# Attention scores as split float32r products, with the SBUF plan reworked to hold the split operands and direct x loads into X1

A Trainium2 kernel in raw Bass, reviewed for correctness before it was run.

## The reference

~~~python
import numpy as np
import jax
import jax.numpy as jnp
def _softmax(x, axis=-1):
    return jax.nn.softmax(x, axis=axis)
def _gelu(x):
    return jax.nn.gelu(x, approximate=True)
def _silu(x):
    return jax.nn.silu(x)
def _sigmoid(x):
    return jax.nn.sigmoid(x)
def _layernorm(x, axis=-1, eps=1e-05):
    m = jnp.mean(x, axis=axis, keepdims=True)
    v = jnp.var(x, axis=axis, keepdims=True)
    return (x - m) / jnp.sqrt(v + eps)
def _scatter_add(tgt, idx, src, axis=0):
    return tgt.at[idx].add(src)
def _segment_sum(src, seg, n):
    return jax.ops.segment_sum(src, seg, n)
kernel_name = 'mk_macaron_d1_jaxref_r2_974712'
def setup_inputs(seed: int=0):
    np.random.seed(seed)
    _w = jnp.asarray
    def _L0_attn_setup():
        import jax, jax.numpy as jnp
        import numpy as np
        B, S, DIM, H = (2, 1024, 512, 16)
        D = DIM // H
        def _xavier(key, shape):
            a = float(np.sqrt(6.0 / (shape[0] + shape[1])))
            return jax.random.uniform(key, shape, minval=-a, maxval=a, dtype=jnp.float32)
        def _split_heads(t):
            b, s, _ = t.shape
            return t.reshape(b, s, H, D).transpose(0, 2, 1, 3).reshape(b * H, s, D)
        key = jax.random.key(seed)
        ks = jax.random.split(key, 8)
        x = jax.random.normal(ks[0], (B, S, DIM), dtype=jnp.float32)
        Wq = _xavier(ks[1], (DIM, DIM))
        Wk = _xavier(ks[2], (DIM, DIM))
        Wv = _xavier(ks[3], (DIM, DIM))
        Wo = _xavier(ks[4], (DIM, DIM))
        bq = jax.random.normal(ks[5], (DIM,), dtype=jnp.float32) * 0.02
        bk = jax.random.normal(ks[6], (DIM,), dtype=jnp.float32) * 0.02
        bv = jax.random.normal(ks[7], (DIM,), dtype=jnp.float32) * 0.02
        bo = jnp.zeros((DIM,), dtype=jnp.float32)
        return {'x': x, 'Wq': Wq, 'bq': bq, 'Wk': Wk, 'bk': bk, 'Wv': Wv, 'bv': bv, 'Wo': Wo, 'bo': bo}
    _L0_attn_in = _L0_attn_setup()
    def _L0_ffn_setup():
        import jax, jax.numpy as jnp
        import numpy as np
        B, S, D, E, H, K = (64, 1024, 512, 32, 2048, 8)
        key = jax.random.key(seed)
        k0, k1, k2, k3 = jax.random.split(key, 4)
        x = jax.random.normal(k0, (B, S, D), jnp.float32)
        gate_w = jax.random.normal(k1, (E, D), jnp.float32) * (1.0 / np.sqrt(D))
        gate_b = jnp.zeros((E,), jnp.float32)
        w1 = jax.random.normal(k2, (E, D + 1, H), jnp.float32) * (1.0 / np.sqrt(D + 1))
        w2 = jax.random.normal(k3, (E, H + 1, D), jnp.float32) * (1.0 / np.sqrt(H + 1))
        return {'x': x, 'gate_w': gate_w, 'gate_b': gate_b, 'w1': w1, 'w2': w2}
    _L0_ffn_in = _L0_ffn_setup()
    _d = {'L0_attn_x': _L0_attn_in['x'], 'L0_attn_Wq': _L0_attn_in['Wq'], 'L0_attn_bq': _L0_attn_in['bq'], 'L0_attn_Wk': _L0_attn_in['Wk'], 'L0_attn_bk': _L0_attn_in['bk'], 'L0_attn_Wv': _L0_attn_in['Wv'], 'L0_attn_bv': _L0_attn_in['bv'], 'L0_attn_Wo': _L0_attn_in['Wo'], 'L0_attn_bo': _L0_attn_in['bo'], 'L0_ffn_gate_w': _L0_ffn_in['gate_w'], 'L0_ffn_gate_b': _L0_ffn_in['gate_b'], 'L0_ffn_w1': _L0_ffn_in['w1'], 'L0_ffn_w2': _L0_ffn_in['w2']}
    _x0 = _d['L0_attn_x']
    _d['L0_attn_x'] = jax.random.normal(jax.random.fold_in(jax.random.key(seed), 1), (8, 1024, 512), dtype=_x0.dtype)
    del _x0
    return _d
def reference(L0_attn_x, L0_attn_Wq, L0_attn_bq, L0_attn_Wk, L0_attn_bk, L0_attn_Wv, L0_attn_bv, L0_attn_Wo, L0_attn_bo, L0_ffn_gate_w, L0_ffn_gate_b, L0_ffn_w1, L0_ffn_w2):
    def _L0_attn_ref(x, Wq, bq, Wk, bk, Wv, bv, Wo, bo):
        import jax, jax.numpy as jnp
        import numpy as np
        B, S, DIM, H = (2, 1024, 512, 16)
        D = DIM // H
        def _xavier(key, shape):
            a = float(np.sqrt(6.0 / (shape[0] + shape[1])))
            return jax.random.uniform(key, shape, minval=-a, maxval=a, dtype=jnp.float32)
        def _split_heads(t):
            b, s, _ = t.shape
            return t.reshape(b, s, H, D).transpose(0, 2, 1, 3).reshape(b * H, s, D)
        b, s, _ = x.shape
        q = _split_heads(x @ Wq.T + bq)
        k = _split_heads(x @ Wk.T + bk)
        v = _split_heads(x @ Wv.T + bv)
        q = jnp.exp(q)
        k = jnp.exp(k)
        kv = jnp.cumsum(k[:, :, :, None] * v[:, :, None, :], axis=1)
        k1 = jnp.cumsum(k, axis=1)
        num = jnp.einsum('zsD,zsDd->zsd', q, kv)
        den = jnp.sum(q * k1, axis=-1, keepdims=True)
        out = num / den
        out = out.reshape(b, H, s, D).transpose(0, 2, 1, 3).reshape(b, s, DIM)
        return out @ Wo.T + bo
    def _L0_ffn_ref(x, gate_w, gate_b, w1, w2):
        import jax, jax.numpy as jnp
        import numpy as np
        B, S, D, E, H, K = (64, 1024, 512, 32, 2048, 8)
        b, s, d = x.shape
        logits = jnp.einsum('bsd,ed->bse', x, gate_w) + gate_b
        probs = jax.nn.softmax(logits, axis=-2)
        vals_t, idx_t = jax.lax.top_k(probs.transpose(0, 2, 1), K)
        vals = vals_t.transpose(0, 2, 1)
        idx = idx_t.transpose(0, 2, 1)
        flat_idx = idx.reshape(b, K * E)
        tok = jnp.take_along_axis(x, flat_idx[:, :, None], axis=1)
        tok = tok.reshape(b, K, E, d)
        merged = jnp.einsum('bked,bke->bed', tok, vals)
        ones = jnp.ones(merged.shape[:-1] + (1,), merged.dtype)
        h = jnp.einsum('bei,eih->beh', jnp.concatenate([merged, ones], -1), w1)
        h = jax.nn.gelu(h, approximate=False)
        o = jnp.einsum('bej,ejo->beo', jnp.concatenate([h, ones], -1), w2)
        out_tok = jnp.einsum('beo,bke->bkeo', o, vals).reshape(b, K * E, d)
        out = jnp.zeros_like(x).at[jnp.arange(b)[:, None], flat_idx].add(out_tok)
        return out
    x = L0_attn_x
    x = x + 0.5 * _L0_ffn_ref(_layernorm(x, axis=-1), L0_ffn_gate_w, L0_ffn_gate_b, L0_ffn_w1, L0_ffn_w2)
    x = x + _L0_attn_ref(_layernorm(x, axis=-1), L0_attn_Wq, L0_attn_bq, L0_attn_Wk, L0_attn_bk, L0_attn_Wv, L0_attn_bv, L0_attn_Wo, L0_attn_bo)
    x = x + 0.5 * _L0_ffn_ref(_layernorm(x, axis=-1), L0_ffn_gate_w, L0_ffn_gate_b, L0_ffn_w1, L0_ffn_w2)
    return x
_drawn_inputs = setup_inputs
def setup_inputs(seed=0):
    import zlib
    import numpy as np
    out = dict(_drawn_inputs(seed))
    spreads = {'L0_attn_bo': (0.0, 0.1), 'L0_ffn_gate_b': (0.0, 2.0)}
    factors = {'L0_attn_bq': 64.0, 'L0_attn_bk': 64.0, 'L0_attn_bv': 2.881}
    for name, (base, spread) in spreads.items():
        noise = np.random.default_rng([zlib.crc32(name.encode()), seed]).standard_normal(out[name].shape)
        drawn = base * np.exp(spread * noise) if base else spread * noise
        out[name] = jnp.asarray(drawn.astype(out[name].dtype))
    for name, factor in factors.items():
        out[name] = (out[name] * factor).astype(out[name].dtype)
    return out
~~~

## The kernel before

This version passed the check below.

~~~python
import concourse.bass as bass
from concourse import mybir
from contextlib import ExitStack
class Queue:
    def __init__(self, sem):
        self.sem, self.count, self.items = sem, 0, []
    def __call__(self, fn, *waits, inc=True):
        if inc:
            self.count += 1
        self.items.append((waits, fn, (self.sem, 1) if inc else None))
        return (self.sem, self.count)
    def dma(self, counter, out, in_, *waits):
        counter[1] += 16
        self.items.append((waits, lambda e: e.dma_start(out, in_), (counter[0], 16)))
        return (counter[0], counter[1])
    def wait(self, *waits):
        self.items.append((waits, None, None))
    def issue(self, eng):
        seen = {}
        for waits, fn, inc in self.items:
            for w in waits:
                if w is not None and seen.get(id(w[0]), 0) < w[1]:
                    eng.wait_ge(w[0], w[1])
                    seen[id(w[0])] = w[1]
            if fn is not None:
                ins = fn(eng)
                if inc is not None:
                    ins.then_inc(inc[0], inc[1])
def macaron_block(nc, x, Wq, bq, Wk, bk, Wv, bv, Wo, bo, gate_w, gate_b, w1, w2, out):
    F = mybir.dt.float32
    R = mybir.dt.float32r
    ALU = mybir.AluOpType
    ACT = mybir.ActivationFunctionType
    AX = mybir.AxisListType
    B, S, D, E, H = 8, 1024, 512, 32, 2048
    NT = B * S // 128
    LOWEST = -3.4028234663852886e38
    EPS = 1e-5
    wl = nc.dram_tensor("wl_scratch", (4, 4, 128, D), F).ap()
    x2d = nc.dram_tensor("x2_scratch", (B, S, D), F).ap()
    xs = x.rearrange("b (c p) d -> (b c) p d", p=128)
    x2s = x2d.rearrange("b (c p) d -> (b c) p d", p=128)
    outs = out.rearrange("b (c p) d -> (b c) p d", p=128)
    ctx = ExitStack()
    with ctx:
        SIZE = 57040
        CUT = 38272
        big = ctx.enter_context(nc.sbuf_tensor("big", [128, CUT], F))
        big2 = ctx.enter_context(nc.sbuf_tensor("big2", [128, SIZE - CUT], F))
        base = nc.sbuf_base - 4 * SIZE
        ps = ctx.enter_context(nc.psum_tensor("ps", [128, 8, 512], F))
        def sem(name):
            return ctx.enter_context(nc.semaphore(name))
        class Area:
            def __init__(self, at):
                self.at = at
            def take(self, n):
                self.at += n
                assert self.at <= CUT or self.at - n >= CUT
                return big[:, self.at - n:self.at] if self.at <= CUT else big2[:, self.at - n - CUT:self.at - CUT]
        a = Area(0)
        ring = [a.take(4096) for _ in range(4)]
        wth_at = a.at
        a.take(8192)
        m_at = a.at
        M = [a.take(2048).rearrange("p (h t) -> p h t", h=2) for _ in range(2)]
        obd_at = a.at
        OBD = a.take(4096).rearrange("p (b n) -> p b n", b=8)
        MG = a.take(1120).rearrange("p (k c) -> p k c", k=4)
        B1, B2 = a.take(512), a.take(512)
        IDN, TRI, MBD = (a.take(128) for _ in range(3))
        tri_at = a.at
        a.take(256)
        SEL = a.take(288)
        GT = a.take(128).rearrange("p (k e) -> p k e", k=4)
        BQ, BK, BV, BO = (a.take(512) for _ in range(4))
        SM = a.take(256)
        xn3_at = a.at
        NX = 12
        XN3 = [a.take(512) for _ in range(NX)]
        XL = [a.take(512) for _ in range(2)]
        XT3 = [a.take(512).rearrange("p (k t) -> p k t", k=4) for _ in range(2)]
        L = a.take(1024)
        MT = a.take(256).rearrange("p (c e) -> p c e", c=8)
        PR3 = a.take(512)
        qb_at = a.at
        QB = a.take(2048).rearrange("p (g r t) -> p g r t", g=4, r=4)
        ST = a.take(2048).rearrange("p (g n) -> p g n", g=4)
        KT, QH, QT, KV, TMP = (a.take(512) for _ in range(5))
        kh_at = a.at
        a.take(1024)
        ath_at = a.at
        a.take(1024)
        assert a.at <= SIZE
        assert xn3_at == CUT
        s = Area(8192)
        PR = s.take(512)
        X1 = [s.take(512) for _ in range(3)]
        X2, XN = s.take(512), s.take(512)
        xt_at = s.at
        s.take(2048)
        Qs = [s.take(512) for _ in range(2)]
        k_at = s.at
        s.take(1024)
        Vs = [s.take(512) for _ in range(2)]
        assert s.at == 16384
        def halves(name, at, n, dt=R):
            return nc.alloc_sbuf_tensor_at(name, [128, n], dt, offset=base + 4 * at)
        WTH = [halves(f"wth{m}", wth_at + 2048 * m, 2048)[:, :].rearrange("p (k n) -> p k n", k=4) for m in range(4)]
        WTL = [halves(f"wtl{m}", 2048 * m, 2048)[:, :].rearrange("p (k n) -> p k n", k=4) for m in range(4)]
        XTH = [halves(f"xth{i}", xt_at + 512 * i, 512)[:, :].rearrange("p (k t) -> p k t", k=4) for i in range(2)]
        XTL = [halves(f"xtl{i}", xt_at + 1024 + 512 * i, 512)[:, :].rearrange("p (k t) -> p k t", k=4)
               for i in range(2)]
        ATH, ATL = (halves(f"at{i}", ath_at + 512 * i, 512)[:, :] for i in range(2))
        Ks = [halves(f"keys{i}", k_at + 512 * i, 512, F)[:, :] for i in range(2)]
        KH, KL = (halves(f"kh{i}", kh_at + 512 * i, 512)[:, :] for i in range(2))
        UPTO, AFTER = (halves(f"tri{i}", tri_at + 128 * i, 128)[:, :] for i in range(2))
        f = Area(xn3_at)
        HG = [f.take(512) for _ in range(2)]
        HT = [f.take(512) for _ in range(2)]
        PT = [f.take(512) for _ in range(2)]
        WLS = [halves(f"wls{i}", f.at + 512 * i, 512)[:, :] for i in range(2)]
        wst = Area(qb_at)
        WST = [wst.take(2048).rearrange("p (k n) -> p k n", k=4) for _ in range(2)]
        GW = WST[0][0:32, 0, :]
        fx = Area(wth_at)
        FX = [fx.take(512) for _ in range(20)]
        XT4 = [big[:, obd_at + 2048 * i:obd_at + 2048 * i + 2048].rearrange("p (k t) -> p k t", k=4) for i in range(2)]
        fx = Area(qb_at)
        FX += [fx.take(512) for _ in range(8)]
        NF = len(FX)
        XLA = [t[:, at:at + 2048].rearrange("p (t d) -> p t d", t=4)
               for t, at in [(big, wth_at + 2048 * i) for i in range(4)] + [(big2, 2048 * i) for i in range(3)]
               + [(big2, qb_at - CUT), (big2, qb_at + 2048 - CUT)]]
        NX4 = len(XLA)
        TILES = [[XLA[n // 4][:, n % 4, :] for n in range(4 * NX4)], XN3]
        ST6 = [SM[:, 8 * i:8 * i + 6] for i in range(4)]
        MV = [SM[:, 32 + 4 * i:34 + 4 * i] for i in range(4)]
        VE = [SM[:, 48 + i:49 + i] for i in range(4)]
        RS = [SM[:, 52 + i:53 + i] for i in range(4)]
        NHALF = SM[:, 56:57]
        GB = SM[:, 57:58]
        T8 = SM[:, 64:72]
        NMX = SM[:, 72:73]
        SUM = SM[:, 73:74]
        RSUM = SM[:, 74:75]
        DEN = SM[:, 80:96]
        RDEN = SM[:, 96:112]
        MVG = [SM[:, 112 + 8 * i:120 + 8 * i].rearrange("p (t m) -> p t m", m=2) for i in range(2)]
        VEG, RSG, NMG = ([SM[:, at + 4 * i:at + 4 + 4 * i] for i in range(2)] for at in (128, 136, 144))
        pe, dve, act, pool = (Queue(sem(n)) for n in ("s_pe", "s_dve", "s_act", "s_pool"))
        sp = Queue(sem("s_sp"))
        def counter(name):
            return [sem(name), 0]
        c_ring = [counter(f"c_ring{i}") for i in range(4)]
        c_x = [counter(f"c_x{i}") for i in range(9)]
        c_x2 = [counter(f"c_x2{i}") for i in range(2)]
        c_fl = [counter(f"c_fl{i}") for i in range(NF)]
        c_fs = [counter(f"c_fs{i}") for i in range(NF)]
        c_wst = [counter(f"c_wst{i}") for i in range(2)]
        c_b1, c_b2, c_bias, c_gb, c_gw = (counter(n) for n in ("c_b1", "c_b2", "c_bias", "c_gb", "c_gw"))
        free = [None] * 8
        def mm(o, l, r, start, stop):
            return lambda e: nc.tensor.matmul(o, l, r, start=start, stop=stop, skip_group_check=True)
        def tr(o, i, n=128):
            return lambda e: nc.tensor.transpose(o, i, IDN[0:n, 0:n])
        def copy_act(o, i):
            return lambda e: nc.scalar.copy(o, i)
        def tt(o, p, q, op):
            return lambda e: nc.vector.tensor_tensor(o, p, q, op)
        def const(o, v):
            return pool(lambda e: nc.gpsimd.memset(o, v), (pool.sem, pool.count))
        const(IDN, 0.0)
        const(TRI, 1.0)
        const(MBD, 0.0)
        const(SEL, 0.0)
        const(NHALF, -0.5)
        const(MG[:, :, 256:280], 0.0)
        def select(t, pattern, cm, base, op, fill):
            return pool(lambda e: nc.gpsimd.affine_select(out=t, in_=t, compare_op=op, fill=fill, base=base,
                                                          pattern=pattern, channel_multiplier=cm),
                        (pool.sem, pool.count))
        t_idn = select(IDN, [[-1, 128]], 1, 0, ALU.not_equal, 1.0)
        select(TRI, [[1, 128]], -1, 0, ALU.is_ge, 0.0)
        for r in range(4):
            t_cst = pool(lambda e, r=r: nc.gpsimd.memset(MBD[32 * r:32 * r + 32, 32 * r:32 * r + 32], 1.0),
                         (pool.sem, pool.count))
        for j in range(4):
            t_cst = select(SEL[:, 0:287], [[-1, 287]], 32, 31 - 1024 * j, ALU.not_equal, 1.0)
        t_tri = act(copy_act(UPTO, TRI), t_cst)
        t_tri = act(lambda e: nc.scalar.activation(AFTER, TRI, ACT.Identity, scale=-1.0, bias=1.0), t_cst)
        ring_tok, ring_free = {}, [None] * 4
        def load_chunk(g, *waits):
            e, part = (g // 4) % E, g % 4
            slot = g % 4
            if part < 2:
                src = w1[e, 0:512, :].rearrange("(p k) n -> p k n", k=4)[:, 2 * part:2 * part + 2, :]
                dst = ring[slot].rearrange("p (k n) -> p k n", k=2)
            else:
                src = w2[e, 0:2048, :].rearrange("(j c i) n -> c j (i n)", j=4, i=4)[:, 2 * part - 4:2 * part - 2, :]
                dst = ring[slot].rearrange("p (j n) -> p j n", j=2)
            ring_tok[g] = sp.dma(c_ring[slot], dst, src, ring_free[slot], *waits)
        ln_n, mv_free = [0], [None] * 4
        def stats(src, src_tok):
            i = ln_n[0] % 4
            ln_n[0] += 1
            t = dve(lambda e: nc.vector.bn_stats(ST6[i], src), src_tok)
            t = dve(lambda e: nc.vector.bn_aggr(MV[i], ST6[i]), t, mv_free[i])
            t = dve(lambda e: nc.vector.tensor_scalar(VE[i], MV[i][:, 1:2], EPS, None, ALU.add), t)
            return i, pool(lambda e: nc.gpsimd.tensor_tensor(RS[i], VE[i], NHALF, ALU.pow), t)
        def apply(stat, src, dst, *waits):
            i, t = stat
            mv_free[i] = dve(lambda e: nc.vector.tensor_scalar(dst, src, MV[i][:, 0:1], RS[i], ALU.subtract, ALU.mult),
                           t, *waits)
            return mv_free[i]
        order = list(range(8))
        def bank(among=range(8)):
            k = next(k for k in order if k in among)
            order.remove(k)
            order.append(k)
            return k
        ANY, NOT_S = (0, 1, 4, 5, 6, 7), (0, 1)
        banks, tbanks = [range(8)], [range(8)]
        xt3_free = [None, None]
        logit_tok = {}
        mt_free = [None]
        l_free = [None] * 4
        xt3_tok = {}
        def gate_transpose(n, src, tok):
            k = bank(tbanks[0])
            for j in range(4):
                t = pe(tr(ps[:, k, 128 * j:128 * j + 128], src[:, 128 * j:128 * j + 128]),
                       tok, free[k], t_idn, inc=j == 3)
            i = n % 2
            free[k] = xt3_tok[n] = act(copy_act(XT3[i], ps[:, k, :].rearrange("p (k t) -> p k t", k=4)),
                                       t, xt3_free[i])
        def gate_logits(n):
            b, c, i = n // 8, n % 8, n % 2
            q = 32 * (b % 4)
            k = bank(banks[0])
            for j in range(4):
                t = pe(mm(ps[q:q + 32, k, 0:128], GT[:, j, :], XT3[i][:, j, :], j == 0, j == 3),
                       xt3_tok[n], free[k], t_gt, inc=j == 3)
            xt3_free[i] = t
            free[k] = logit_tok[n] = act(
                lambda e: nc.scalar.activation(L[q:q + 32, 128 * c:128 * c + 128], ps[q:q + 32, k, 0:128],
                                               ACT.Identity, bias=GB[q:q + 32, :]), t, t_gb, l_free[b % 4])
        def topk(b, m):
            q = 32 * (b % 4)
            R_ = slice(q, q + 32)
            W = M[m][R_, b // 4, :]
            t = dve(lambda e: nc.vector.max(T8[R_, :], L[R_, :]), logit_tok[8 * b + 7])
            t2 = dve(lambda e: nc.vector.match_replace(W, T8[R_, :], L[R_, :], LOWEST), t)
            t = dve(lambda e: nc.vector.tensor_scalar(NMX[R_, :], T8[R_, 0:1], -1.0, None, ALU.mult), t)
            t2 = dve(tt(W, L[R_, :], W, ALU.not_equal), t2)
            return act(lambda e: nc.scalar.activation(L[R_, :], L[R_, :], ACT.Exp, bias=NMX[R_, :],
                                                      accum_out=SUM[R_, :]), t, t2), t2
        def weights(b, m, toks):
            q = 32 * (b % 4)
            R_ = slice(q, q + 32)
            W = M[m][R_, b // 4, :]
            t = dve(lambda e: nc.vector.reciprocal(RSUM[R_, :], SUM[R_, :]), toks[0])
            l_free[b % 4] = t = dve(lambda e: nc.vector.scalar_tensor_tensor(
                out=W, in0=L[R_, :], scalar=RSUM[R_, :], in1=W, op0=ALU.mult, op1=ALU.mult), t, toks[1])
            return t
        def merge_transpose(b, m, tok):
            q = 32 * (b % 4)
            k = bank(banks[0])
            for c in range(8):
                t = pe(lambda e, c=c: nc.tensor.transpose(ps[:, k, 32 * c:32 * c + 32],
                                                          M[m][q:q + 32, b // 4, 128 * c:128 * c + 128],
                                                          IDN[q:q + 32, q:q + 32]), tok, free[k], inc=c == 7)
            free[k] = t = act(copy_act(MT, ps[:, k, 0:256].rearrange("p (c e) -> p c e", c=8)), t, mt_free[0])
            return t
        def merge_tokens(b, m, tok, xn_tok):
            k = bank(banks[0])
            for h in range(2):
                for c in range(4):
                    t = pe(mm(ps[32 * c:32 * c + 32, k, :], MT[:, 4 * h + c, :], TILES[m][(8 * b + 4 * h + c) % len(TILES[m])],
                              h == 0, h == 1), tok, xn_tok, free[k], inc=h == 1 and c == 3)
            mt_free[0] = merged[b + 8 * m] = t
            free[k] = t = act(copy_act(PR3, ps[:, k, :]), t, pr3_free[0])
            return t
        def merge_end(b, tok):
            k = bank(banks[0])
            for j in range(4):
                t = pe(tr(ps[:, k, 128 * j:128 * j + 128], PR3.rearrange("p (c k) -> p k c", k=4)[:, j, :]),
                       tok, free[k], inc=j == 3)
            pr3_free[0] = t
            free[k] = mg_tok[b] = dve(lambda e: nc.vector.tensor_reduce(
                MG[:, :, 0:256].rearrange("p k (e b) -> p k e b", b=8)[:, :, :, b],
                ps[:, k, :].rearrange("p (k q e) -> p k e q", k=4, q=4), AX.X, ALU.add), t, mg_free[0])
        pend = {}
        def gate(b, m, step):
            if step == 0:
                pend[b] = topk(b, m)
            elif step == 1:
                pend[b] = weights(b, m, pend[b])
            elif step == 2:
                pend[b] = merge_transpose(b, m, pend[b])
            elif step == 3:
                pend[b] = merge_tokens(b, m, pend[b], xn_tok[8 * b + 7])
            elif step == 4:
                merge_end(b, pend[b])
        merged = {}
        pr3_free = [None]
        mg_tok, mg_free = {}, [None]
        t_gw = sp.dma(c_gw, GW, gate_w)
        for r in range(4):
            t_gb = sp.dma(c_gb, GB[32 * r:32 * r + 32, :], gate_b.rearrange("(e a) -> e a", a=1))
        xl_tok, xl_free = {}, [None] * 4
        def load_x(g, *waits):
            xl_tok[g] = sp.dma(c_x[g % NX4], XLA[g % NX4], xs[4 * g:4 * g + 4].rearrange("t p d -> p t d"), *waits)
        for g in range(7):
            load_x(g)
        k = bank()
        for j in range(4):
            t = pe(lambda e, j=j, k=k: nc.tensor.transpose(ps[:, k, 32 * j:32 * j + 32], GW[:, 128 * j:128 * j + 128],
                                                      IDN[0:32, 0:32]), t_gw, t_idn, inc=j == 3)
        free[k] = t_gt = act(copy_act(GT, ps[:, k, 0:128].rearrange("p (k e) -> p k e", k=4)), t)
        for g in range(7, NX4):
            load_x(g, t_gt)
        xn_tok, stat = {}, {}
        NG = NT // 4
        rs_tok, nm_tok, norm_tok, xt4_tok, xt4_free = {}, {}, {}, {}, [None] * 2
        def stats4(g):
            i = g % 2
            ts = []
            for j in range(4):
                ts.append(dve(lambda e, j=j: nc.vector.bn_stats(ST6[j], XLA[g % NX4][:, j, :]), xl_tok[g]))
            for j in range(4):
                t = dve(lambda e, j=j: nc.vector.bn_aggr(MVG[i][:, j, :], ST6[j]), ts[j])
            t = dve(lambda e: nc.vector.tensor_scalar(VEG[i], MVG[i][:, :, 1], EPS, None, ALU.add), t)
            rs_tok[g] = pool(lambda e: nc.gpsimd.tensor_tensor(RSG[i], VEG[i], NHALF.broadcast_to([128, 4]), ALU.pow),
                             t, nm_tok.get(g - 2), norm_tok.get(g - 2))
        def norm_mean(g):
            i = g % 2
            nm_tok[g] = dve(lambda e: nc.vector.scalar_tensor_tensor(
                out=NMG[i], in0=MVG[i][:, :, 0], scalar=-1.0, in1=RSG[i], op0=ALU.mult, op1=ALU.mult), rs_tok[g],
                norm_tok.get(g - 2))
        def norm(g, j):
            i = g % 2
            norm_tok[g] = xn_tok[4 * g + j] = act(lambda e: nc.scalar.activation(
                XLA[g % NX4][:, j, :], XLA[g % NX4][:, j, :], ACT.Identity, bias=NMG[i][:, j:j + 1],
                scale=RSG[i][:, j:j + 1]), nm_tok[g])
        def transposed(g, j):
            i, n = g % 2, 4 * g + j
            k = bank()
            for m in range(4):
                t = pe(tr(ps[:, k, 128 * m:128 * m + 128], XLA[g % NX4][:, j, 128 * m:128 * m + 128]),
                       xn_tok[n], free[k], t_idn, inc=m == 3)
            dst = XT4[i][:, :, 128 * j:128 * j + 128]
            src = ps[:, k, :].rearrange("p (k t) -> p k t", k=4)
            if j == 3 or (j == 1 and g % 2 == 0):
                free[k] = xt4_tok[n] = dve(lambda e: nc.vector.tensor_copy(dst, src), t, xt4_free[i])
            else:
                free[k] = xt4_tok[n] = act(copy_act(dst, src), t, xt4_free[i])
        def logits4(g):
            b, i = g // 2, g % 2
            q = 32 * (b % 4)
            k = bank()
            for j in range(4):
                t = pe(mm(ps[q:q + 32, k, :], GT[:, j, :], XT4[i][:, j, :], j == 0, j == 3),
                       xt4_tok[4 * g + 2], xt4_tok[4 * g + 3], free[k], t_gt, inc=j == 3)
            xt4_free[i] = t
            free[k] = logit_tok[4 * g + 3] = act(
                lambda e: nc.scalar.activation(L[q:q + 32, 512 * i:512 * i + 512], ps[q:q + 32, k, :],
                                               ACT.Identity, bias=GB[q:q + 32, :]), t, t_gb, l_free[b % 4])
        def batch(g, after):
            b = (g - after) // 2
            return [b] if (g - after) % 2 == 0 and 0 <= b < B else []
        for g in range(-2, NG + 5):
            if 0 <= g + 1 < NG:
                norm_mean(g + 1)
            if g + 2 < NG:
                stats4(g + 2)
            for b in batch(g, 4):
                pend[b] = weights(b, 0, pend[b])
            for b in batch(g, 6):
                merge_end(b, pend[b])
            for j in range(4):
                if 0 <= g < NG:
                    transposed(g, j)
                if 0 <= g + 1 < NG:
                    norm(g + 1, j)
            if 0 <= g - 1 < NG:
                logits4(g - 1)
            for b in batch(g, 4):
                pend[b] = merge_transpose(b, 0, pend[b])
            for b in batch(g, 5):
                pend[b] = merge_tokens(b, 0, pend[b], xn_tok[8 * b + 7])
                for n in (2 * b + NX4, 2 * b + 1 + NX4):
                    if n < NG:
                        load_x(n, merged[b])
            for b in batch(g, 3):
                pend[b] = topk(b, 0)
            if g in (7, 9, 11, 13):
                load_chunk((g - 7) // 2)
        t_obd0 = pool(lambda e: nc.gpsimd.memset(big[:, obd_at:obd_at + 4096], 0.0), xt4_free[0], xt4_free[1])
        def experts(first, extra):
            hb, tb, pb = {}, {}, {}
            h_tok, hg_tok, ht_tok, pt_tok, hgf, htf, ptf = {}, {}, {}, {}, [None] * 2, [None] * 2, [None] * 2
            o_last = None
            for e in range(E + 1):
                if e < E:
                    g = first + 4 * e
                    i = e % 2
                    k = i
                    for j in range(4):
                        r = 32 * j + e
                        pe(mm(ps[32 * j:32 * j + 32, k, :], IDN[:, r:r + 1].broadcast_to([128, 32]), B1,
                              True, False), free[k], t_b1, mg_tok[7], inc=False)
                    for kt in range(4):
                        v = ring[(g + kt // 2) % 4].rearrange("p (k n) -> p k n", k=2)
                        for j in range(4):
                            t = pe(mm(ps[32 * j:32 * j + 32, k, :], MG[:, kt, 8 * e:8 * e + 32],
                                      v[:, kt % 2, 512 * j:512 * j + 512], False, kt == 3),
                                   ring_tok[g + kt // 2], inc=kt % 2 == 1 and j == 3)
                        if kt % 2 == 1:
                            slot = (g + kt // 2) % 4
                            ring_free[slot] = t
                            if g + kt // 2 + 4 < first + 128:
                                load_chunk(g + kt // 2 + 4)
                    mg_free[0] = t
                    free[k] = t = act(lambda q, i=i, k=k: nc.scalar.activation(HG[i], ps[:, k, :], ACT.Gelu),
                                      t, hgf[i])
                    hg_tok[e] = t
                if e >= 1:
                    p = e - 1
                    i = p % 2
                    for half in range(2):
                        off = 128 * half + 31 - p
                        t = pe(mm(ps[:, 6 + half, :], SEL[:, off:off + 128], PT[i], p == 0, p == E - 1),
                               pt_tok[p], free[6 + half], t_cst)
                    ptf[i] = o_last = t
                if e < E:
                    i = e % 2
                    k = 2 + i
                    for q in range(4):
                        t = pe(tr(ps[:, k, 128 * q:128 * q + 128],
                                  HG[i].rearrange("p (c t) -> p t c", t=4)[:, q, :]),
                               hg_tok[e], free[k], inc=q == 3)
                    hgf[i] = t
                    free[k] = t = dve(lambda q, i=i, k=k: nc.vector.tensor_copy(HT[i], ps[:, k, :]), t, htf[i])
                    k = 4 + i
                    for j in range(4):
                        v = ring[(g + 2 + j // 2) % 4].rearrange("p (j i n) -> p j i n", j=2, i=4)
                        for q in range(4):
                            t2 = pe(mm(ps[32 * q:32 * q + 32, k, :], HT[i][:, 128 * q + 32 * j:128 * q + 32 * j + 32],
                                       v[:, j % 2, q, :], j == 0, j == 3),
                                    t, free[k], ring_tok[g + 2 + j // 2], inc=j % 2 == 1 and q == 3)
                        if j % 2 == 1:
                            slot = (g + 2 + j // 2) % 4
                            ring_free[slot] = t2
                            if g + 2 + j // 2 + 4 < first + 128:
                                load_chunk(g + 2 + j // 2 + 4)
                    htf[i] = t2
                    free[k] = pt_tok[e] = act(copy_act(PT[i], ps[:, k, :]), t2, ptf[i])
                    extra(e)
            toks = []
            for b in range(B):
                q = 32 * (b % 4)
                R = slice(q, q + 32)
                toks.append(dve(tt(OBD[R, b, :], ps[R, 6 + b // 4, :], B2[R, :], ALU.add), o_last, t_b2, t_obd0,
                                obd_free[0]))
            free[6] = free[7] = toks[-1]
            return toks
        obd_free = [None]
        for j in range(4):
            t_b1 = sp.dma(c_b1, B1[32 * j:32 * j + 32, :], w1[:, 512, 512 * j:512 * j + 512])
            t_b2 = sp.dma(c_b2, B2[32 * j:32 * j + 32, :], w2[:, 2048, :])
        for t_, s_ in ((BQ, bq), (BK, bk), (BV, bv), (BO, bo)):
            t_bias = sp.dma(c_bias, t_, s_.partition_broadcast(128))
        wl_tok, wls_free = [None], [None] * 2
        c_wls = [counter(f"c_wls{i}") for i in range(2)]
        c_wl = counter("c_wl")
        wst_free = [t_gt, None]
        wst_tok = {}
        def prepare(e):
            if e % 6 == 0 and e < 24:
                m = e // 6
                wst_tok[m] = act.dma(c_wst[m % 2], WST[m % 2],
                                     (Wq, Wk, Wv, Wo)[m].rearrange("(o p) i -> p o i", p=128), wst_free[m % 2])
            m, kt = e // 6, e % 6 - 1
            if 0 <= kt < 4 and m < 4:
                k = 6 - 6 + 2 + (e + 1) % 2
                for o in range(4):
                    t = pe(tr(ps[:, k, 128 * o:128 * o + 128], WST[m % 2][:, o, 128 * kt:128 * kt + 128]),
                           wst_tok[m], free[k], inc=o == 3)
                wst_free[m % 2] = t
                t = act(copy_act(WTH[m][:, kt, :], ps[:, k, :]), t, xl_free[3])
                i = (4 * m + kt) % 2
                free[k] = t = dve(tt(WLS[i], ps[:, k, :], WTH[m][:, kt, :].bitcast(F), ALU.subtract), t, wls_free[i])
                wl_tok[0] = wls_free[i] = act.dma(c_wls[i], wl[m, kt], WLS[i].bitcast(F), t)
        o_tok = experts(0, prepare)
        for m in range(4):
            t_w = sp.dma(c_wl, WTL[m].bitcast(F), wl[m].rearrange("k p n -> p k n"),
                         wls_free[0], wls_free[1], ring_free[0], ring_free[1])
        fl_tok, fs_tok = {}, {}
        def load_f(n, *waits, on=sp):
            fl_tok[n] = on.dma(c_fl[n % NF], FX[n % NF], x2s[n], fs_tok.get(n - NF), x2_tok[NT - 1], *waits)
        x1_tok, x1b_tok, x2_tok, xnt_tok, xt_tok = {}, {}, {}, {}, {}
        q_tok, k_tok, v_tok = {}, {}, {}
        x1_free, x2_free, xnf, xtf = [None] * 3, [None] * 2, [None], [None] * 2
        xl_free = [None] * 2
        kf, vf = [[], []], [[], []]
        once = {n_: None for n_ in ("KT", "QH", "QT", "QB", "AT", "KV", "TMP", "KH", "ST")}
        kv_tok = pr_tok = None
        z_qb = pool(lambda e: nc.gpsimd.memset(QB, 0.0), wst_free[0], wst_free[1])
        def residual(n):
            b, c = n // 8, n % 8
            k = bank(ANY)
            t = pe(mm(ps[:, k, :], M[0][:, b // 4, 128 * c:128 * c + 128], OBD[:, b, :], True, True),
                   free[k], o_tok[b], o_tok[7])
            obd_free[0] = t
            i, j = n % 3, n % 2
            free[k] = xl_free[j] = x1_tok[n] = dve(
                lambda e: nc.vector.scalar_tensor_tensor(out=X1[i], in0=ps[:, k, :], scalar=0.5, in1=XL[j],
                                                         op0=ALU.mult, op1=ALU.add),
                t, xl_tok[NT + n], x1_free[i], ring_free[2], ring_free[3])
            stat[n] = stats(X1[i], x1_tok[n])
        def x_apply(n):
            i = n % 3
            xnt_tok[n] = apply(stat[n], X1[i], XN, xnf[0])
            x1b_tok[n] = pool(lambda e: nc.gpsimd.tensor_tensor(X1[i], X1[i], BO, ALU.add), xnt_tok[n], t_bias)
        def load_x1(n):
            i = n % 2
            xl_tok[NT + n] = sp.dma(c_x[i], XL[i], xs[n], xl_free[i])
        def x_transpose(n):
            k, i = bank(NOT_S), n % 2
            for j in range(4):
                t = pe(tr(ps[:, k, 128 * j:128 * j + 128], XN[:, 128 * j:128 * j + 128]),
                       xnt_tok[n], free[k], inc=j == 3)
            xnf[0] = t
            v = ps[:, k, :].rearrange("p (k t) -> p k t", k=4)
            t = act(copy_act(XTH[i], v), t, xtf[i])
            free[k] = xt_tok[n] = dve(tt(XTL[i], v, XTH[i].bitcast(F), ALU.subtract), t)
        def project(n, w, dst, bias, exp, waits):
            k, i = bank(NOT_S if w == 2 else ANY), n % 2
            for j in range(4):
                pe(mm(ps[:, k, :], XTH[i][:, j, :], WTH[w][:, j, :], j == 0, False), xt_tok[n], free[k], t_w, inc=False)
                pe(mm(ps[:, k, :], XTH[i][:, j, :], WTL[w][:, j, :], False, False), inc=False)
                t = pe(mm(ps[:, k, :], XTL[i][:, j, :], WTH[w][:, j, :], False, j == 3), inc=j == 3)
            if w == 2:
                xtf[i] = t
            free[k] = t = dve(tt(dst, ps[:, k, :], bias, ALU.add), t, t_bias, *waits)
            if exp:
                t = act(lambda e: nc.scalar.activation(dst, dst, ACT.Exp), t)
            return t
        def h4(t):
            return t.rearrange("p (g n) -> p g n", g=4)
        for n in range(2):
            load_x1(n)
        banks[0], tbanks[0] = ANY, NOT_S
        for n in range(-3, NT + 6):
            live = 0 <= n < NT
            nxt = 0 <= n + 1 < NT
            if live:
                b, c, i = n // 8, n % 8, n % 2
                if c < 7:
                    pe(mm(ps[:, 2, :], AFTER, KH, False, False), pr_tok, inc=False)
                    once["KH"] = pe(mm(ps[:, 2, :], AFTER, KL, False, False))
            if 0 <= n + 2 < NT:
                residual(n + 2)
                if n + 4 < NT:
                    load_x1(n + 4)
            if live:
                k = bank(ANY)
                for g in range(4):
                    t = pe(tr(ps[:, k, 128 * g:128 * g + 128], Ks[i][:, 128 * g:128 * g + 128]), free[k], k_tok[n],
                           inc=g == 3)
                free[k] = kt_tok = act(copy_act(KT, ps[:, k, :]), t, once["KT"])
                k = bank(ANY)
                for g in range(4):
                    t = pe(tr(ps[:, k, 128 * g:128 * g + 128], QH[:, 128 * g:128 * g + 128]), free[k], qh_tok,
                           inc=g == 3)
                once["QH"] = t
                for r in range(4):
                    R_ = slice(32 * r, 32 * r + 32)
                    tq = act(copy_act(QB[R_, :, r, :], ps[R_, k, :].rearrange("p (g t) -> p g t", g=4)),
                             t, once["QB"], z_qb)
                free[k] = qt_tok = act(copy_act(QT, ps[:, k, :]), t, once["QT"])
            if nxt:
                q_tok[n + 1] = project(n + 1, 0, Qs[(n + 1) % 2], BQ, True, [])
            if 0 <= n + 2 < NT:
                x_apply(n + 2)
            if n >= 1 and n - 1 < NT:
                xn_tok[n - 1] = apply(x2_stat, X2, XN3[(n - 1) % NX], merged.get(8 + (n - 1 - NX) // 8 if n > NX else None))
                x2_free[1] = xn_tok[n - 1]
            if nxt:
                j = (n + 1) % 2
                k_tok[n + 1] = project(n + 1, 1, Ks[j], BK, True, kf[j])
                t = act(copy_act(KH, Ks[j]), k_tok[n + 1], once["KH"])
                kh_tok = pool(lambda e, j=j: nc.gpsimd.tensor_tensor(KL, Ks[j], KH.bitcast(F), ALU.subtract),
                              t, once["KH"])
                kf[j] = [kh_tok]
            if 0 <= n + 2 < NT:
                x_transpose(n + 2)
            if 1 <= n <= NT:
                gate_transpose(n - 1, XN3[(n - 1) % NX], xn_tok[n - 1])
            if live:
                s_tok = []
                for g in range(4):
                    s_tok.append(pe(mm(ps[:, 4 + g, :], h4(KT)[:, g, :], QB[:, g, :, :], True, True),
                                    free[4 + g], kt_tok, tq))
                once["KT"] = once["QB"] = s_tok[3]
                for g in range(4):
                    free[4 + g] = st_tok = dve(tt(h4(ST[:, g, :]), h4(ps[:, 4 + g, :]),
                                                  TRI.unsqueeze(1).broadcast_to([128, 4, 128]), ALU.mult),
                                               s_tok[g], once["ST"])
            if nxt:
                v_tok[n + 1] = project(n + 1, 2, Vs[(n + 1) % 2], BV, False, vf[(n + 1) % 2])
            if live:
                for g in range(4):
                    if c:
                        ti = pe(mm(ps[:, 3, 128 * g:128 * g + 128], h4(KV)[:, g, :], h4(QT)[:, g, :], True, False),
                                free[3], kv_tok, qt_tok, inc=g == 3)
                    for r in range(4):
                        o = ps[32 * r:32 * r + 32, 3, 128 * g:128 * g + 128]
                        t = pe(mm(o, Vs[i][:, 128 * g + 32 * r:128 * g + 32 * r + 32],
                                  ST[:, g, 128 * r:128 * r + 128], c == 0, True), free[3], st_tok, v_tok[n],
                               inc=g == 3 and r == 3)
                once["ST"] = once["QT"] = t
                if c:
                    once["KV"] = ti
                t = act(copy_act(ATH, ps[:, 3, :]), t, once["AT"])
                free[3] = at_tok = dve(tt(ATL, ps[:, 3, :], ATH.bitcast(F), ALU.subtract), t)
            if nxt:
                j, first = (n + 1) % 2, (n + 1) % 8 == 0
                pe(mm(ps[:, 2, :], UPTO, KH, first, False), kh_tok, t_tri, pr_tok, inc=False)
                once["KH"] = t = pe(mm(ps[:, 2, :], UPTO, KL, False, False))
                pr_tok = t = dve(tt(PR, ps[:, 2, :], Qs[j], ALU.mult), t, q_tok[n + 1])
                t = dve(lambda e: nc.vector.tensor_reduce(DEN, PR.rearrange("p (h d) -> p h d", h=16),
                                                          AX.X, ALU.add), t)
                t = dve(lambda e: nc.vector.reciprocal(RDEN, DEN), t)
                qh_tok = dve(tt(QH.rearrange("p (h d) -> p h d", h=16), Qs[j].rearrange("p (h d) -> p h d", h=16),
                                RDEN.unsqueeze(2).broadcast_to([128, 16, 32]), ALU.mult), t, once["QH"])
            if live and c < 7:
                k = bank(ANY)
                for g in range(4):
                    t = pe(mm(ps[:, k, 128 * g:128 * g + 128], Ks[i][:, 128 * g:128 * g + 128],
                              Vs[i][:, 128 * g:128 * g + 128], True, True), free[k], inc=g == 3)
                dst = KV if c == 0 else TMP
                free[k] = kv_tok = dve(tt(h4(dst), h4(ps[:, k, :]), MBD.unsqueeze(1).broadcast_to([128, 4, 128]),
                                          ALU.mult), t, once["KV"], once["TMP"])
                if c:
                    kv_tok = once["TMP"] = pool(lambda e: nc.gpsimd.tensor_tensor(KV, KV, TMP, ALU.add), kv_tok)
            if live:
                t = (pe.sem, pe.count)
                kf[i] = kf[i] + [t]
                vf[i] = [t]
            if live:
                k = bank(ANY)
                for g in range(4):
                    pe(mm(ps[:, k, :], h4(ATH)[:, g, :], WTH[3][:, g, :], g == 0, False), free[k], at_tok, inc=False)
                    pe(mm(ps[:, k, :], h4(ATH)[:, g, :], WTL[3][:, g, :], False, False), inc=False)
                    t = pe(mm(ps[:, k, :], h4(ATL)[:, g, :], WTH[3][:, g, :], False, g == 3), inc=g == 3)
                once["AT"] = t
                j = n % 3
                free[k] = x1_free[j] = t = dve(tt(X2, ps[:, k, :], X1[j], ALU.add), t, x1b_tok[n], x2_free[0], x2_free[1])
                x2_free[0] = x2_tok[n] = sp.dma(c_x2[i], x2s[n], X2, t)
                x2_stat = stats(X2, t)
            if 1 <= n <= NT:
                gate_logits(n - 1)
            if n >= 9:
                gate((n - 9) // 8, 1, (n - 9) % 8)
            if n == NT - 2:
                load_chunk(128, (pe.sem, pe.count))
            if n == NT:
                att = [(pe.sem, pe.count), (dve.sem, dve.count), (pool.sem, pool.count), (act.sem, act.count)]
                for g in range(129, 132):
                    load_chunk(g, x2_free[0], *att)
                for m in range(NF):
                    load_f(m, *att)
        o_tok = experts(128, lambda e: None)
        for n in range(NT):
            b, c, i = n // 8, n % 8, n % NF
            k = n % 6
            t = pe(mm(ps[:, k, :], M[1][:, b // 4, 128 * c:128 * c + 128], OBD[:, b, :], True, True),
                   free[k], o_tok[b], o_tok[7])
            free[k] = t = dve(lambda e, i=i, k=k: nc.vector.scalar_tensor_tensor(
                out=FX[i], in0=ps[:, k, :], scalar=0.5, in1=FX[i], op0=ALU.mult, op1=ALU.add), t, fl_tok[n])
            fs_tok[n] = sp.dma(c_fs[i], outs[n], FX[i], t)
            if n >= 4 and n - 4 + NF < NT:
                load_f(n - 4 + NF, on=act)
        sp.wait(*[fs_tok[n] for n in range(NT - NF, NT)])
        block = ctx.enter_context(nc.Block())
        @block.sync
        def _(eng):
            sp.issue(eng)
        @block.gpsimd
        def _(eng):
            pool.issue(eng)
        @block.scalar
        def _(eng):
            act.issue(eng)
        @block.vector
        def _(eng):
            dve.issue(eng)
        @block.tensor
        def _(eng):
            pe.issue(eng)
_INS = ["x", "Wq", "bq", "Wk", "bk", "Wv", "bv", "Wo", "bo"]
_FFN = ["gate_w", "gate_b", "w1", "w2"]
def kernel(**inputs):
    import numpy as _np
    import concourse.bacc as _bacc
    from concourse import mybir as _mybir
    from concourse.bass_utils import run_bass_kernel_spmd as _run
    nc = _bacc.Bacc("TRN2", target_bir_lowering=False, num_devices=1, dynamic_dma_scratch_size=1024)
    arrays, args = {}, []
    for name in ["L0_attn_" + n for n in _INS] + ["L0_ffn_" + n for n in _FFN]:
        a = _np.ascontiguousarray(inputs[name])
        arrays[f"in_{name}"] = a
        args.append(nc.dram_tensor(f"in_{name}", a.shape, _mybir.dt.from_np(a.dtype), kind="ExternalInput").ap())
    out = nc.dram_tensor("out_x", (8, 1024, 512), _mybir.dt.float32, kind="ExternalOutput").ap()
    macaron_block(nc, *args, out)
    r = _run(nc, [arrays], core_ids=[0])
    return r.results[0]["out_x"]
~~~

## The change

The causal score product K·Qᵀ was one full fp32 matmul per head group. It now uses three float32r matmuls, with the transposed keys and the block-diagonal queries each split into a rounded high part and a residual low part. Room for the extra operands comes from normalising q in place, sharing PR with TMP, dropping XL by loading x straight into a four-deep X1, and placing the key halves over B1/B2. The two expert biases are reloaded before the second feed-forward pass.

~~~diff
--- before.py
+++ after.py
@@ -66,8 +66,9 @@
         M = [a.take(2048).rearrange("p (h t) -> p h t", h=2) for _ in range(2)]
         obd_at = a.at
         OBD = a.take(4096).rearrange("p (b n) -> p b n", b=8)
         MG = a.take(1120).rearrange("p (k c) -> p k c", k=4)
+        b_at = a.at
         B1, B2 = a.take(512), a.take(512)
         IDN, TRI, MBD = (a.take(128) for _ in range(3))
         tri_at = a.at
         a.take(256)
@@ -77,26 +78,27 @@
         SM = a.take(256)
         xn3_at = a.at
         NX = 12
         XN3 = [a.take(512) for _ in range(NX)]
-        XL = [a.take(512) for _ in range(2)]
         XT3 = [a.take(512).rearrange("p (k t) -> p k t", k=4) for _ in range(2)]
         L = a.take(1024)
         MT = a.take(256).rearrange("p (c e) -> p c e", c=8)
         PR3 = a.take(512)
         qb_at = a.at
-        QB = a.take(2048).rearrange("p (g r t) -> p g r t", g=4, r=4)
+        a.take(2048)
         ST = a.take(2048).rearrange("p (g n) -> p g n", g=4)
-        KT, QH, QT, KV, TMP = (a.take(512) for _ in range(5))
+        qbl_at = a.at
+        a.take(2048)
+        QT, KV, TMP = (a.take(512) for _ in range(3))
+        PR = TMP
         kh_at = a.at
         a.take(1024)
         ath_at = a.at
         a.take(1024)
         assert a.at <= SIZE
         assert xn3_at == CUT
         s = Area(8192)
-        PR = s.take(512)
-        X1 = [s.take(512) for _ in range(3)]
+        X1 = [s.take(512) for _ in range(4)]
         X2, XN = s.take(512), s.take(512)
         xt_at = s.at
         s.take(2048)
         Qs = [s.take(512) for _ in range(2)]
@@ -110,8 +112,11 @@
         WTL = [halves(f"wtl{m}", 2048 * m, 2048)[:, :].rearrange("p (k n) -> p k n", k=4) for m in range(4)]
         XTH = [halves(f"xth{i}", xt_at + 512 * i, 512)[:, :].rearrange("p (k t) -> p k t", k=4) for i in range(2)]
         XTL = [halves(f"xtl{i}", xt_at + 1024 + 512 * i, 512)[:, :].rearrange("p (k t) -> p k t", k=4)
                for i in range(2)]
+        QBH, QBL = (halves(f"qb{i}", at, 2048)[:, :].rearrange("p (g r t) -> p g r t", g=4, r=4)
+                    for i, at in enumerate((qb_at, qbl_at)))
+        KTH, KTL = (halves(f"kt{i}", b_at + 512 * i, 512)[:, :] for i in range(2))
         ATH, ATL = (halves(f"at{i}", ath_at + 512 * i, 512)[:, :] for i in range(2))
         Ks = [halves(f"keys{i}", k_at + 512 * i, 512, F)[:, :] for i in range(2)]
         KH, KL = (halves(f"kh{i}", kh_at + 512 * i, 512)[:, :] for i in range(2))
         UPTO, AFTER = (halves(f"tri{i}", tri_at + 128 * i, 128)[:, :] for i in range(2))
@@ -465,11 +470,14 @@
                                 obd_free[0]))
             free[6] = free[7] = toks[-1]
             return toks
         obd_free = [None]
-        for j in range(4):
-            t_b1 = sp.dma(c_b1, B1[32 * j:32 * j + 32, :], w1[:, 512, 512 * j:512 * j + 512])
-            t_b2 = sp.dma(c_b2, B2[32 * j:32 * j + 32, :], w2[:, 2048, :])
+        def load_biases(*waits):
+            for j in range(4):
+                t = sp.dma(c_b1, B1[32 * j:32 * j + 32, :], w1[:, 512, 512 * j:512 * j + 512], *waits)
+                t2 = sp.dma(c_b2, B2[32 * j:32 * j + 32, :], w2[:, 2048, :], *waits)
+            return t, t2
+        t_b1, t_b2 = load_biases()
         for t_, s_ in ((BQ, bq), (BK, bk), (BV, bv), (BO, bo)):
             t_bias = sp.dma(c_bias, t_, s_.partition_broadcast(128))
         wl_tok, wls_free = [None], [None] * 2
         c_wls = [counter(f"c_wls{i}") for i in range(2)]
@@ -500,33 +508,32 @@
         def load_f(n, *waits, on=sp):
             fl_tok[n] = on.dma(c_fl[n % NF], FX[n % NF], x2s[n], fs_tok.get(n - NF), x2_tok[NT - 1], *waits)
         x1_tok, x1b_tok, x2_tok, xnt_tok, xt_tok = {}, {}, {}, {}, {}
         q_tok, k_tok, v_tok = {}, {}, {}
-        x1_free, x2_free, xnf, xtf = [None] * 3, [None] * 2, [None], [None] * 2
-        xl_free = [None] * 2
+        x1_free, x2_free, xnf, xtf = [None] * 4, [None] * 2, [None], [None] * 2
         kf, vf = [[], []], [[], []]
-        once = {n_: None for n_ in ("KT", "QH", "QT", "QB", "AT", "KV", "TMP", "KH", "ST")}
+        once = {n_: None for n_ in ("KT", "QT", "QB", "AT", "KV", "TMP", "KH", "ST")}
         kv_tok = pr_tok = None
-        z_qb = pool(lambda e: nc.gpsimd.memset(QB, 0.0), wst_free[0], wst_free[1])
+        pool(lambda e: nc.gpsimd.memset(QBL.bitcast(F), 0.0))
+        z_qb = pool(lambda e: nc.gpsimd.memset(QBH.bitcast(F), 0.0), wst_free[0], wst_free[1])
         def residual(n):
             b, c = n // 8, n % 8
             k = bank(ANY)
             t = pe(mm(ps[:, k, :], M[0][:, b // 4, 128 * c:128 * c + 128], OBD[:, b, :], True, True),
                    free[k], o_tok[b], o_tok[7])
             obd_free[0] = t
-            i, j = n % 3, n % 2
-            free[k] = xl_free[j] = x1_tok[n] = dve(
-                lambda e: nc.vector.scalar_tensor_tensor(out=X1[i], in0=ps[:, k, :], scalar=0.5, in1=XL[j],
-                                                         op0=ALU.mult, op1=ALU.add),
-                t, xl_tok[NT + n], x1_free[i], ring_free[2], ring_free[3])
+            i = n % 4
+            free[k] = x1_tok[n] = dve(
+                lambda e: nc.vector.scalar_tensor_tensor(out=X1[i], in0=ps[:, k, :], scalar=0.5, in1=X1[i],
+                                                         op0=ALU.mult, op1=ALU.add), t, xl_tok[NT + n])
             stat[n] = stats(X1[i], x1_tok[n])
         def x_apply(n):
-            i = n % 3
+            i = n % 4
             xnt_tok[n] = apply(stat[n], X1[i], XN, xnf[0])
             x1b_tok[n] = pool(lambda e: nc.gpsimd.tensor_tensor(X1[i], X1[i], BO, ALU.add), xnt_tok[n], t_bias)
         def load_x1(n):
-            i = n % 2
-            xl_tok[NT + n] = sp.dma(c_x[i], XL[i], xs[n], xl_free[i])
+            i = n % 4
+            xl_tok[NT + n] = sp.dma(c_x[i], X1[i], xs[n], x1_free[i], ring_free[2], ring_free[3])
         def x_transpose(n):
             k, i = bank(NOT_S), n % 2
             for j in range(4):
                 t = pe(tr(ps[:, k, 128 * j:128 * j + 128], XN[:, 128 * j:128 * j + 128]),
@@ -548,9 +555,9 @@
                 t = act(lambda e: nc.scalar.activation(dst, dst, ACT.Exp), t)
             return t
         def h4(t):
             return t.rearrange("p (g n) -> p g n", g=4)
-        for n in range(2):
+        for n in range(4):
             load_x1(n)
         banks[0], tbanks[0] = ANY, NOT_S
         for n in range(-3, NT + 6):
             live = 0 <= n < NT
@@ -561,26 +568,28 @@
                     pe(mm(ps[:, 2, :], AFTER, KH, False, False), pr_tok, inc=False)
                     once["KH"] = pe(mm(ps[:, 2, :], AFTER, KL, False, False))
             if 0 <= n + 2 < NT:
                 residual(n + 2)
-                if n + 4 < NT:
-                    load_x1(n + 4)
+            if 4 <= n + 3 < NT:
+                load_x1(n + 3)
             if live:
                 k = bank(ANY)
                 for g in range(4):
                     t = pe(tr(ps[:, k, 128 * g:128 * g + 128], Ks[i][:, 128 * g:128 * g + 128]), free[k], k_tok[n],
                            inc=g == 3)
-                free[k] = kt_tok = act(copy_act(KT, ps[:, k, :]), t, once["KT"])
+                t = act(copy_act(KTH, ps[:, k, :]), t, once["KT"])
+                free[k] = kt_tok = dve(tt(KTL, ps[:, k, :], KTH.bitcast(F), ALU.subtract), t, once["KT"])
                 k = bank(ANY)
                 for g in range(4):
-                    t = pe(tr(ps[:, k, 128 * g:128 * g + 128], QH[:, 128 * g:128 * g + 128]), free[k], qh_tok,
+                    t = pe(tr(ps[:, k, 128 * g:128 * g + 128], Qs[i][:, 128 * g:128 * g + 128]), free[k], qh_tok,
                            inc=g == 3)
-                once["QH"] = t
+                qt_tok = act(copy_act(QT, ps[:, k, :]), t, once["QT"])
                 for r in range(4):
                     R_ = slice(32 * r, 32 * r + 32)
-                    tq = act(copy_act(QB[R_, :, r, :], ps[R_, k, :].rearrange("p (g t) -> p g t", g=4)),
-                             t, once["QB"], z_qb)
-                free[k] = qt_tok = act(copy_act(QT, ps[:, k, :]), t, once["QT"])
+                    v = ps[R_, k, :].rearrange("p (g t) -> p g t", g=4)
+                    tq = act(copy_act(QBH[R_, :, r, :], v), t, once["QB"], z_qb)
+                    tql = dve(tt(QBL[R_, :, r, :], v, QBH[R_, :, r, :].bitcast(F), ALU.subtract), tq, once["QB"])
+                free[k] = tql
             if nxt:
                 q_tok[n + 1] = project(n + 1, 0, Qs[(n + 1) % 2], BQ, True, [])
             if 0 <= n + 2 < NT:
                 x_apply(n + 2)
@@ -600,10 +609,12 @@
                 gate_transpose(n - 1, XN3[(n - 1) % NX], xn_tok[n - 1])
             if live:
                 s_tok = []
                 for g in range(4):
-                    s_tok.append(pe(mm(ps[:, 4 + g, :], h4(KT)[:, g, :], QB[:, g, :, :], True, True),
-                                    free[4 + g], kt_tok, tq))
+                    pe(mm(ps[:, 4 + g, :], h4(KTH)[:, g, :], QBH[:, g, :, :], True, False),
+                       free[4 + g], kt_tok, tq, inc=False)
+                    pe(mm(ps[:, 4 + g, :], h4(KTH)[:, g, :], QBL[:, g, :, :], False, False), tql, inc=False)
+                    s_tok.append(pe(mm(ps[:, 4 + g, :], h4(KTL)[:, g, :], QBH[:, g, :, :], False, True)))
                 once["KT"] = once["QB"] = s_tok[3]
                 for g in range(4):
                     free[4 + g] = st_tok = dve(tt(h4(ST[:, g, :]), h4(ps[:, 4 + g, :]),
                                                   TRI.unsqueeze(1).broadcast_to([128, 4, 128]), ALU.mult),
@@ -628,14 +639,14 @@
             if nxt:
                 j, first = (n + 1) % 2, (n + 1) % 8 == 0
                 pe(mm(ps[:, 2, :], UPTO, KH, first, False), kh_tok, t_tri, pr_tok, inc=False)
                 once["KH"] = t = pe(mm(ps[:, 2, :], UPTO, KL, False, False))
-                pr_tok = t = dve(tt(PR, ps[:, 2, :], Qs[j], ALU.mult), t, q_tok[n + 1])
+                pr_tok = t = dve(tt(PR, ps[:, 2, :], Qs[j], ALU.mult), t, q_tok[n + 1], once["TMP"])
                 t = dve(lambda e: nc.vector.tensor_reduce(DEN, PR.rearrange("p (h d) -> p h d", h=16),
                                                           AX.X, ALU.add), t)
                 t = dve(lambda e: nc.vector.reciprocal(RDEN, DEN), t)
-                qh_tok = dve(tt(QH.rearrange("p (h d) -> p h d", h=16), Qs[j].rearrange("p (h d) -> p h d", h=16),
-                                RDEN.unsqueeze(2).broadcast_to([128, 16, 32]), ALU.mult), t, once["QH"])
+                qh_tok = dve(tt(Qs[j].rearrange("p (h d) -> p h d", h=16), Qs[j].rearrange("p (h d) -> p h d", h=16),
+                                RDEN.unsqueeze(2).broadcast_to([128, 16, 32]), ALU.mult), t)
             if live and c < 7:
                 k = bank(ANY)
                 for g in range(4):
                     t = pe(mm(ps[:, k, 128 * g:128 * g + 128], Ks[i][:, 128 * g:128 * g + 128],
@@ -655,9 +666,9 @@
                     pe(mm(ps[:, k, :], h4(ATH)[:, g, :], WTH[3][:, g, :], g == 0, False), free[k], at_tok, inc=False)
                     pe(mm(ps[:, k, :], h4(ATH)[:, g, :], WTL[3][:, g, :], False, False), inc=False)
                     t = pe(mm(ps[:, k, :], h4(ATL)[:, g, :], WTH[3][:, g, :], False, g == 3), inc=g == 3)
                 once["AT"] = t
-                j = n % 3
+                j = n % 4
                 free[k] = x1_free[j] = t = dve(tt(X2, ps[:, k, :], X1[j], ALU.add), t, x1b_tok[n], x2_free[0], x2_free[1])
                 x2_free[0] = x2_tok[n] = sp.dma(c_x2[i], x2s[n], X2, t)
                 x2_stat = stats(X2, t)
             if 1 <= n <= NT:
@@ -667,9 +678,11 @@
             if n == NT - 2:
                 load_chunk(128, (pe.sem, pe.count))
             if n == NT:
                 att = [(pe.sem, pe.count), (dve.sem, dve.count), (pool.sem, pool.count), (act.sem, act.count)]
-                for g in range(129, 132):
+                load_chunk(129, x2_free[0], *att)
+                t_b1, t_b2 = load_biases(*att)
+                for g in range(130, 132):
                     load_chunk(g, x2_free[0], *att)
                 for m in range(NF):
                     load_f(m, *att)
         o_tok = experts(128, lambda e: None)
~~~

## The check

The check is the build for the chip, then a run in the instruction-level simulator with its race detector on. The run must end, and the outputs must be finite and agree with the reference within bounds. The ways it can end:

A. it passes
B. a data race: two accesses to the same memory (SBUF, PSUM or DRAM) that nothing orders, a PSUM bank conflict among them
C. a semaphore race: a wait that different increments can meet, or an increment or clear that is not ordered with a wait and can change what the wait sees
D. deadlock or hang: instructions wait on each other for ever, whether the build finds the cycle, the simulator stops, or the run times out
E. NaN or inf turns up in an output or on the way
F. wrong values: finite, but they differ from the reference by more than the check allows
G. a read of memory that was never written or still holds another tile's data, or an access out of bounds
H. the build refuses the kernel: no space, an operand or instruction that the hardware rules do not allow, or a check of the builder such as low-precision accumulation
I. the chip stops the program with an error

## The review, before the run

**Layout.** `xn3_at` is still 38272, so the CUT assertion holds.
- XN3 ends at 44416, XT3 at 45440, L at 46464, MT at 46720 and PR3 at 47232, which is `qb_at`.
- QBH ends at 49280, ST at 51328, QBL at 53376, and QT/KV/TMP at 54912. The KH and AT pairs end at 56960, under 57040.
- XLA[7..8], WST and FX[20..27] cover `qb_at`..+4096, which is exactly QBH and ST. QBL overlaps none of them, so its memset without waits is safe.
- The `s` area still ends at 16384, because four X1 replace PR plus three X1.

**X1 ring.** At trip n, `load_x1(n + 3)` waits on `x1_free[(n+3)%4]`, which tile n-1 set in the previous trip.
- That DVE op itself waited on `x1b_tok`, so the Pool add is covered.
- Tiles 0..3 load before the loop behind `ring_free[2], ring_free[3]`; trips 1..60 load tiles 4..63. `residual(n + 2)` always finds its load already queued.
- `c_x[0..3]` each stand at 32 after phase one. Every later load is issued only after the earlier one was consumed, so one DMA is in flight per semaphore.

**KTH/KTL over B1/B2.** The first ACT write follows a PE transpose that comes after every B1 matmul in PE order. B2's last reader is DVE, well before the first KTL write.
- `load_biases(*att)` at n == NT waits on the PE, DVE, Pool and ACT counts, after the last score matmuls at n = 63.
- `c_b1` and `c_b2` go from 64 to 128. `experts` reads `t_b1`/`t_b2` through its closure, so the second pass waits for 128.

**KTH/KTL reuse.** KTL waits on the ACT copy, and PE waits on `kt_tok`, which covers both halves. The next writes wait on `once["KT"]`, the last score matmul.

**QBH/QBL.** `z_qb` counts both memsets. ACT waits on it, and DVE and PE inherit that order through `tq` and `tql`. The next trip's writes wait on `once["QB"]`. `free[k] = tql` follows the QT copy, all four QBH copies and all four subtractions.

**PR = TMP.** The PR write now waits on `once["TMP"]`, the Pool read. The later TMP write follows `reciprocal`, which waited for the reduce that reads PR. At n = 63, c is 7, so no TMP write occurs.

**In-place q.** PR reads Qs[j] before the normalising multiply, on the same engine with waits between. The PE transpose waits on `qh_tok`. The next `project` into that buffer waits on a later PE token, so the transpose has finished. No later reader needs unnormalised q.

**Deadlock.** Every wait names a token made earlier in emission order, so no cycle exists.

**Numerics.** High·high, high·low and low·high are summed in one fp32 PSUM group. Only low·low is dropped, as in the existing projections. Off-diagonal blocks are zero in both halves.

**Least trust: the QBH/QBL loop.** ACT copies quadrant r+1 of a bank while DVE subtracts from quadrant r of the same bank, with nothing ordering the two. Both are reads at disjoint partitions. The Trainium skill's PSUM page puts collisions per bank and 32-partition quadrant, and reports different quadrants of one bank running clean. The QT copy reads all four quadrants, but it precedes the first `tq`. A detector that worked by whole bank would object.

**Second doubt: builder rules.** `memset(QBH.bitcast(F), 0.0)` writes float32 into storage that a float32r matmul reads. Zero is exact under any rounding. WTL is already filled through a float32 view by DMA and accepted, though a compute producer doing this is new. Score shapes match the earlier version: [128,128] stationary, [128,4,128] moving, [128,512] out.

Chances: A 76%, B 9%, C 1%, D 1%, E 1%, F 4%, G 1%, H 6%, I 1%.

Forecast: A.

## The result

The version passed the check.

## Why

The run passed. It decides the whole, but no run isolates one ordering. What follows is read from the code, and every slip named is not run.

**X1 as load target.** Trip n queues tile n+3 into slot (n+3)%4, the slot of tile n-1. `load_x1` waits on `x1_free[i]`, set in the trip before by the DVE add into X2. That add also waits on `x1b_tok[n]`, so the Pool add of BO is covered. The first four loads wait on `ring_free[2], ring_free[3]`, because X1 lies inside ring slot 2. That wait used to sit on the DVE write. Leaving it there alone would have let the DMA overwrite weights still being read.

**KTH/KTL over B1/B2.** The second pass needs the biases again. `t_b1, t_b2 = load_biases(*att)` waits for all four compute queues. Each counter goes from 64 to 128, four DMAs of 16 per load. `experts` reads both names from the enclosing function, so its second call waits for 128. Had the new tokens stayed local to a nested function, the second pass would have waited for 64, already reached, and could have read key halves as biases.

**QBH/QBL.** `once["QB"]` is the last of the twelve score matmuls, and both the ACT copies and the DVE subtractions wait on it. The first matmul waits on `kt_tok, tq` and the second on `tql`. `kt_tok` is now the DVE token for KTL, which itself follows the ACT copy of KTH. Keeping the ACT token there would have left the read of KTL without its direct wait. `free[k] = tql` releases the bank after the last reader, because the last `tql` waits on the last `tq`, and the QT copy now precedes all four copies on ACT.

**Same bank, two engines.** ACT may copy quadrant r+1 while DVE reads quadrant r. These are reads on disjoint partitions. The Trainium skill's PSUM page places collisions per bank and 32-partition quadrant. Leaving the QT copy last, as before, with the subtractions now interleaved, would have let a read of all four quadrants meet a DVE read of one.

**PR = TMP.** The PR write waits on `once["TMP"]`. From the code this is already implied: the masked product goes to TMP only for c from 1 to 6, and in the next trip PE waits on `kv_tok` before the matmuls whose result leads through ATH to ATL on DVE, ahead of the PR write. In the other direction, `reciprocal` waits for the reduce over PR before DVE reaches the TMP write.

**In-place q.** PR is formed from Qs[j] before the normalising multiply, on one engine with waits between. The transpose waits on `qh_tok`. Each buffer is rewritten two tiles later, after a PE token that follows that transpose.

**Numbers.** The score group starts once per bank and sums high·high, high·low and low·high. Of the four half products only low·low is dropped, as in the projections of the earlier version, which passed. Both halves are zeroed off the diagonal blocks.

The evidence does not settle how wide the error margin was, or whether the race detector works by quadrant, by bytes, or ignores pairs of reads. It also gives no timing.

## On a chip

The overlapping ACT and DVE reads of different quadrants of one bank are the place to watch; the Trainium skill's PSUM page reports that pattern clean on trn2, but this kernel was not run on a chip. Nothing shown establishes that the chip rounds float32r as the simulator does, so the accuracy of the split products remains open there.

## The review in hindsight

The forecast was right. The deciding steps were following the moved `ring_free` wait into `load_x1`, counting `c_b1` and `c_b2` from 64 to 128 with the closure reading the new tokens, and settling the shared bank by quadrant instead of by bank. The two residual doubts, a detector working by whole bank and a builder refusal of the float32-view memset, were fairly sized. The run shows that neither stopped the kernel.

There is one real flaw of method. For KTL over B2 it wrote that "B2's last reader is DVE, well before the first KTL write". Distance in a queue is not an ordering. The wait that closes it is there: `residual` makes PE wait on `o_tok[7]`, the last DVE read of B2, and the DVE op after it waits on that PE token.

It also credited `once["TMP"]` with ordering PR after the Pool read, without noticing that the path through `kv_tok` already does.

## What to carry to other kernels

When buffers are merged or laid over one another, list the last reader of the old content on each engine and find the wait that carries each to the new writer, which may now be a DMA instead of a compute op. When an operand is split in two, check that the token the consumer waits on covers the later half and that the bank's release follows every reader. Data that is overwritten and reloaded needs new tokens that the consumer really reads. Where two engines read one PSUM bank at once, settle it by bank and 32-partition quadrant.
